# A change to a kernel

A Trainium2 kernel in Tile. Each change is traced through the code before it is run; then its result is given, and at the end why.

## The inputs

From the reference program:

~~~python
kernel_name = 'mk_adj_resnorm_d2_adj_256_4917a7'
_drawn_inputs = setup_inputs
def setup_inputs(seed: int = 0):
    np.random.seed(seed)
    _w = jnp.asarray
    def _rec_inputs():
        import jax
        import jax.numpy as jnp
        _gk = jax.random.key(seed)
        x = -0.0002928 + 1 * jax.random.normal(jax.random.fold_in(_gk, 1), (8, 2048, 256), jnp.float32)
        _a = jax.random.bernoulli(jax.random.fold_in(_gk, 2), 0.00390625, (2048, 2048))
        _a = jnp.logical_or(_a, jnp.swapaxes(_a, -1, -2))
        _a = jnp.logical_or(_a, jnp.eye(2048, dtype=bool))
        adj = _a.astype(jnp.int32)
        return x, adj
    x, adj = _rec_inputs()
    def _L0_gnn_setup():
        import jax, jax.numpy as jnp
        import numpy as np
        ALPHA = 0.2
        NEG_INF = -1000000000000.0
        key = jax.random.key(seed)
        k1, k2, k3, k4, k5 = jax.random.split(key, 5)
        B, N, C_in, C_out = (8, 2048, 256, 256)
        inp = jax.random.normal(k1, (B, N, C_in), dtype=jnp.float32)
        adj = jax.random.randint(k2, (N, N), 0, 2, dtype=jnp.int32)
        limit = 1.414 * np.sqrt(6.0 / (C_in + C_out))
        W1 = jax.random.uniform(k3, (C_in, C_out), jnp.float32, -limit, limit)
        W2 = jax.random.uniform(k4, (C_in, C_out), jnp.float32, -limit, limit)
        W3 = jax.random.uniform(k5, (C_in, C_out), jnp.float32, -limit, limit)
        return {'inp': inp, 'adj': adj, 'W1': W1, 'W2': W2, 'W3': W3}
    _L0_gnn_all = _L0_gnn_setup()
    _L0_gnn_in = {k: v for k, v in _L0_gnn_all.items() if k in ('W1', 'W2', 'W3', )}
    del _L0_gnn_all
    def _L1_gnn_setup():
        import jax, jax.numpy as jnp
        import numpy as np
        IN_DIM = 256
        OUT_DIM = 64
        NUM_HEADS = 4
        ALPHA = 0.2
        NEG_INF = -9000000000000000.0
        key = jax.random.key(seed)
        k1, k2, k3, k4 = jax.random.split(key, 4)
        B, N = (4, 2048)
        h = jax.random.normal(k1, (B, N, IN_DIM), dtype=jnp.float32)
        adj = jax.random.randint(k2, (N, N), 0, 2, dtype=jnp.int32)
        W = jax.random.normal(k3, (IN_DIM, NUM_HEADS * OUT_DIM), dtype=jnp.float32) * (1.0 / np.sqrt(IN_DIM))
        a = jax.random.normal(k4, (2 * OUT_DIM,), dtype=jnp.float32) * (1.0 / np.sqrt(2 * OUT_DIM))
        return {'h': h, 'adj': adj, 'W': W, 'a': a}
    _L1_gnn_all = _L1_gnn_setup()
    _L1_gnn_in = {k: v for k, v in _L1_gnn_all.items() if k in ('W', 'a', )}
    del _L1_gnn_all
    return {
        "x": x,
        "adj": adj,
        "L0_gnn_W1": _L0_gnn_in["W1"],
        "L0_gnn_W2": _L0_gnn_in["W2"],
        "L0_gnn_W3": _L0_gnn_in["W3"],
        "L1_gnn_W": _L1_gnn_in["W"],
        "L1_gnn_a": _L1_gnn_in["a"],
    }
def setup_inputs(seed=0):
    import zlib
    import numpy as np
    out = dict(_drawn_inputs(seed))
    spreads = {}
    factors = {}
    for name, (base, spread) in spreads.items():
        noise = np.random.default_rng([zlib.crc32(name.encode()), seed]).standard_normal(out[name].shape)
        drawn = base * np.exp(spread * noise) if base else spread * noise
        out[name] = jnp.asarray(drawn.astype(out[name].dtype))
    for name, factor in factors.items():
        out[name] = (out[name] * factor).astype(out[name].dtype)
    return out
~~~

## The kernel

This version passes the check below. Parts that the changes do not touch are left out, as marked.

~~~python
import math
from collections import deque
from contextlib import ExitStack
from functools import partial
from heapq import heappop, heappush
import concourse.bass as bass
import concourse.tile as tile
from concourse import mybir
from concourse.bass import ts
from concourse.masks import make_identity
from concourse._compat import with_exitstack
F32 = mybir.dt.float32
BF16 = mybir.dt.bfloat16
I32 = mybir.dt.int32
I16 = mybir.dt.int16
I8 = mybir.dt.int8
AF = mybir.ActivationFunctionType
ALU = mybir.AluOpType
AX = mybir.AxisListType
PSUM = bass.MemoryType.PSUM
AT = bass.IndirectOffsetOnAxis
P = 128
ALPHA = 0.2
EPS = 1e-5
H = 4
D = 64
MASKED = -127.0
DOWN = 2.0**-60
UP = 2.0**60
LOWEST = -3.0e38
SLOTS = (36, 24, 22, 21, 20, 19, 19, 18, 17, 17, 16, 15, 15, 14, 13, 12)
CHUNK = 2
RING = 16
SPLIT = 16
LEAD = 5
LATE = 6
SLACK = 9
AHEAD = 2
BLOCKS = 24
SHARE = 5
FAR = float(2**16)
class Weights:
    def __init__(self, nc, const, tmp, ps_tile, w1, w2, w3, wq, a, C, tag):
        KC = C // P
        self.ident = const.tile([P, P], F32, tag="ident", name=f"{tag}ident")
        make_identity(nc, self.ident)
        self.mhalf = const.tile([P, 1], F32, tag="mhalf", name=f"{tag}mhalf")
        nc.gpsimd.memset(self.mhalf, -0.5)
        self.roots = const.tile([P, 2], F32, tag="roots", name=f"{tag}roots")
        nc.gpsimd.memset(self.roots[:, 0:1], EPS)
        nc.gpsimd.memset(self.roots[:, 1:2], -math.log(2.0) / 3.0)
        self.w3 = const.tile([P, KC, C], F32, tag="w3", name=f"{tag}w3_sb")
        self.sqs = const.tile([P, KC, C + 3 * H], F32, tag="wqs", name=f"{tag}wqs")
        self.wqs = self.sqs[:, :, H:]
        self.A = const.tile([P, KC, C], F32, tag="A", name=f"{tag}A")
        a_bc = const.tile([P, 2 * D], F32, tag="a_bc", name=f"{tag}a_bc")
        w12 = tmp.tile([P, 2, KC, C], F32, tag="t", name=f"{tag}w12")
        for t, src in ((w12[:, 0], w1), (w12[:, 1], w2), (self.w3, w3)):
            nc.scalar.dma_start(t, src.rearrange("(k p) d -> p k d", p=P))
        nc.scalar.dma_start(self.wqs[:, :, :C], wq.rearrange("(k p) d -> p k d", p=P))
        nc.scalar.dma_start(a_bc, a.rearrange("(o d) -> o d", o=1).to_broadcast([P, 2 * D]))
        self.given = w12, a_bc
        self.of = nc, tmp, ps_tile, C, tag
    def products(self):
        nc, tmp, ps_tile, C, tag = self.of
        w12, a_bc = self.given
        KC = C // P
        wT = tmp.tile([P, 2, KC, C], F32, tag="t", name=f"{tag}wT")
# ... lines 69 to 88 left out
        for k in range(KC):
            for j in range(2):
                prod = tmp.tile([P, H, D], F32, tag="t", name=f"{tag}wa_{k}_{j}")
# ... lines 92 to 101 left out
    def rows_of(self, nc, const, j, C):
        self.wd = const.tile([P, C // P, P], F32, tag="wd", name="wd")
        nc.gpsimd.memset(self.wd, 0.0)
        for k in range(C // P):
            nc.vector.tensor_copy(
                self.wd[:, k, :].rearrange("p (h r) -> p h r", h=H)[:, :, 0],
                self.wqs[:, k, C + (1 - j) * H : C + (2 - j) * H],
            )
@with_exitstack
def fast_path(
    ctx: ExitStack,
    tc: tile.TileContext,
    x: bass.AP,
    adj: bass.AP,
    w1: bass.AP,
    w2: bass.AP,
    w3: bass.AP,
    wq: bass.AP,
    a: bass.AP,
    out: bass.AP,
    flag: bass.AP,
):
    nc = tc.nc
    B, N, C = x.shape
    NT = N // P
    KC = C // P
    HB = B // 2
    HC = HB * C
    MOST = 2 + max(SPLIT - 1, SLOTS[0] // 2)
    HG = HB * H
    HW = HC // 2
    CD = C + H
    QW = 2 * CD
    offs = [sum(SLOTS[:t]) for t in range(NT)]
    total = sum(SLOTS)
    const = ctx.enter_context(tc.tile_pool(name="const", bufs=1))
    ring = ctx.enter_context(tc.tile_pool(name="ring", bufs=RING))
    xop = ctx.enter_context(tc.tile_pool(name="xown", bufs=2))
    xrp = ctx.enter_context(tc.tile_pool(name="xres", bufs=3))
    gp = ctx.enter_context(tc.tile_pool(name="g", bufs=2))
    wp = ctx.enter_context(tc.tile_pool(name="wide", bufs=4))
    qp = ctx.enter_context(tc.tile_pool(name="q", bufs=1))
    hsp = ctx.enter_context(tc.tile_pool(name="hs", bufs=1))
    ep = ctx.enter_context(tc.tile_pool(name="e", bufs=3))
    dp = ctx.enter_context(tc.tile_pool(name="diag", bufs=4))
    sp = ctx.enter_context(tc.tile_pool(name="small", bufs=4))
    ps = ctx.enter_context(tc.tile_pool(name="ps", bufs=4, space=PSUM))
    psa = ctx.enter_context(tc.tile_pool(name="psa", bufs=4, space=PSUM))
    def ps_tile(name):
        return ps.tile([P, 512], F32, tag="ps", name=name)
    def acc_tile(name):
        return psa.tile([P, 512], F32, tag="acc", name=name)
    def ring_tile(name):
        return ring.tile([P, CHUNK * 2 * QW], F32, tag="ring", name=name)
    def wide_tile(name):
        return wp.tile([P, 2 * QW], F32, tag="t", name=name)
    def gather(dst, table, index):
        nc.gpsimd.indirect_dma_start(
            out=dst, out_offset=None, in_=table, in_offset=AT(ap=index, axis=0),
            bounds_check=table.shape[0] - 1, oob_is_err=False,
        )
    def scatter(group, table, index, src):
        nc.gpsimd.engine_nop()
        ins = nc.gpsimd.indirect_dma_start(
            out=table, out_offset=AT(ap=index, axis=0), in_=src, in_offset=None
        )
        tc.declare_no_dep(ins.ins, group=group, reason="no row is written twice")
        tc.add_to_no_dep_group(group, ins.ins)
    xg = [tc.dram_tile([N, HC], F32, name=f"xg_{h}") for h in range(2)]
    edges = tc.dram_tile([N, N], I16, name="edges")
    x1s = [tc.dram_tile([N, HC], F32, name=f"x1s_{h}") for h in range(2)]
    qg = [tc.dram_tile([N, 2 * QW], F32, name=f"qg_{h}") for h in range(2)]
    own_d = [tc.dram_tile([N, HG], F32, name=f"own_{h}") for h in range(2)]
# ... lines 175 to 177 left out
    setup.__enter__()
    w = Weights(nc, const, wp, ps_tile, w1, w2, w3, wq, a, C, "")
    ident = w.ident
    twice = const.tile([P, 64], F32, tag="twice", name="twice")
    nc.vector.tensor_tensor(twice, ident[:, :64], ident[:, 64:], ALU.add)
    adjs = []
    for it in range(NT):
# ... lines 185 to 187 left out
    count = xrp.tile([P, N], I16, tag="xr", name="count")
    nc.gpsimd.iota(count, pattern=[[1, N]], base=1, channel_multiplier=0)
    ids = const.tile([P, NT], F32, tag="ids", name="ids")
# ... lines 191 to 193 left out
    meta = gp.tile([P, NT, 8], F32, tag="g", name="meta")
    nc.gpsimd.memset(meta, 0.0)
    ones = const.tile([P, P], F32, tag="ones", name="ones")
    nc.gpsimd.memset(ones, 1.0)
    deg = const.tile([P, NT], F32, tag="deg", name="deg")
    junk = hsp.tile([P, N], BF16, tag="hs", name="junk")
    def numbered(r):
        v = r.bitcast(I16)[:, :N]
        nc.vector.scalar_tensor_tensor(v, r[:, :N].bitcast(I32), 0.0, count, ALU.is_gt, ALU.mult)
        return v
# ... lines 204 to 211 left out
    key = const.tile([P, NT], F32, tag="key", name="key")
    nc.vector.scalar_tensor_tensor(key, deg, float(N), ids, ALU.mult, ALU.subtract)
    nkey = const.tile([P, NT], F32, tag="nkey", name="nkey")
# ... lines 215 to 227 left out
    rank = const.tile([P, NT], F32, tag="rank", name="rank")
    ranki = const.tile([P, NT], I32, tag="ranki", name="ranki")
    sign = const.tile([P, NT // 2], F32, tag="sign", name="sign")
# ... lines 231 to 250 left out
    w.products()
    metas = wide_tile("metas")[:NT, : P * 8]
    nc.scalar.dma_start(metas, meta_d.rearrange("(t p) n -> t (p n)", p=P))
    ranked = const.tile([P, 2, NT], F32, tag="ranked", name="ranked")
    for i in range(2):
        pm = ps_tile(f"ps_meta_{i}")[:, :NT]
        nc.tensor.transpose(
            pm, metas.rearrange("t (p n) -> t n p", n=8)[:, i, :], ident[:NT, :NT]
        )
        nc.vector.tensor_copy(ranked[:, i, :], pm)
    order = const.tile([P, NT], I32, tag="order", name="order")
    nc.vector.tensor_copy(order, ranked[:, 0, :])
    degs = ranked[:, 1, :]
    orderR = const.tile([P, NT, 2], I32, tag="orderR", name="orderR")
    orderP = const.tile([P, NT, 2], I32, tag="orderP", name="orderP")
    half = const.tile([P, NT, 2], F32, tag="half", name="half")
    oidx = const.tile([P, 2, 2, NT, 2], I32, tag="oidx", name="oidx")
    idx = const.tile([P, total], I32, tag="idx", name="idx")
    neg = const.tile([P, total], F32, tag="neg", name="neg")
    nc.vector.tensor_scalar(
        half.rearrange("p t r -> p (t r)"),
        ids[:, 0:1].to_broadcast([P, 2 * NT]), 63.5, None, ALU.is_gt,
    )
    for r in range(2):
        rr = slice(64 * r, 64 * r + 64)
        pr = ps_tile(f"ps_half_{r}")[:, :NT]
        for c in range(2):
            nc.tensor.matmul(
                pr[64 * c : 64 * c + 64],
                lhsT=ident[rr, rr],
                rhs=ranked[rr, 0, :],
                start=True,
                stop=True,
                tile_position=(64 * r, 64 * c),
            )
        nc.vector.tensor_copy(orderR[:, :, r], pr)
    nc.vector.scalar_tensor_tensor(orderP, orderR, 2.0, half, ALU.mult, ALU.add)
    setup.__exit__(None, None, None)
    ctx.enter_context(tc.manual_schedule(engines={mybir.EngineType.Pool}))
    def checks():
        worst = wide_tile("worst")[:, :P]
        nc.gpsimd.memset(worst, 0.0)
        bad = const.tile([P, NT + 3], F32, tag="bad", name="bad")
        found, known = bad[:, NT + 1 : NT + 2], bad[:, NT + 2 : NT + 3]
        nc.vector.tensor_scalar(bad[:, :NT], degs, 0.5, None, ALU.is_lt)
        listless = wide_tile("listless")[:, :total]
        nc.vector.tensor_scalar(listless, neg, 0.0, 0.0, ALU.is_lt, ALU.add, accum_out=found)
        nc.vector.tensor_reduce(known, degs, AX.X, ALU.add)
        nc.vector.tensor_tensor(known, known, found, ALU.add)
        nc.vector.tensor_scalar(bad[:, NT : NT + 1], known, float(total), None, ALU.not_equal)
        nc.vector.tensor_reduce(worst[:, 0:1], bad[:, : NT + 1], AX.X, ALU.max)
        yield
        pb = ps_tile("ps_bad")
        nc.tensor.transpose(pb[:, :P], worst, ident)
        yield
        most = const.tile([P, 1], F32, tag="most", name="most")
        nc.vector.tensor_reduce(most[0:1, :], pb[0:1, :P], AX.X, ALU.max)
        nc.vector.tensor_copy(flag, most[0:1, :])
        yield
        nc.vector.scalar_tensor_tensor(half, half, 2.0 * N, orderR, ALU.mult, ALU.add)
        for h in range(2):
            for j in range(2):
                nc.vector.tensor_scalar(
                    oidx[:, h, j], half, float((h * HB + j) * N), None, ALU.add
                )
    up = list(range(NT))[::-1]
    def statistics(y, name):
        st = sp.tile([P, 2, nc.vector.BN_STATS_DIM], F32, tag="st", name=f"st_{name}")
        for i in range(2):
            nc.vector.bn_stats(st[:, i, :], y[:, 2 * i : 2 * i + 2, :].rearrange("p b c -> p c b"))
            yield
        mv = st.rearrange("p i (b s) -> p (i b) s", s=3)
        return mv[:, :, 1], mv[:, :, 2]
    def root(mv, name):
        _, var = mv
        z = sp.tile([P, HB], F32, tag="z", name=f"z_{name}", bufs=2)
        nc.scalar.activation(z, var, AF.Ln, bias=w.roots[:, 0:1], scale=1.0 / C)
        nc.scalar.activation(z, z, AF.Exp, bias=w.roots[:, 1:2], scale=-0.5)
        return z
    def factors(mv, z, name):
        mean, var = mv
        rstd = sp.tile([P, HB], F32, tag="rstd", name=f"rstd_{name}")
        nc.vector.scalar_tensor_tensor(rstd, z, 1.0 / C, z, ALU.mult, ALU.mult)
        nc.vector.scalar_tensor_tensor(rstd, var, EPS * C, rstd, ALU.add, ALU.mult)
        nc.vector.scalar_tensor_tensor(
            rstd, rstd, 3.0 * 2.0 ** (-2.0 / 3.0), z, ALU.subtract, ALU.mult, reverse0=True
        )
        nmr = sp.tile([P, HB], F32, tag="nmr", name=f"nmr_{name}")
        nc.vector.scalar_tensor_tensor(nmr, mean, -1.0, rstd, ALU.mult, ALU.mult)
        return rstd, nmr
    def normalise(dst, y, b, rstd, nmr):
        nc.scalar.activation(
            dst[:, b, :], y[:, b, :], AF.Identity,
            bias=nmr[:, b : b + 1], scale=rstd[:, b : b + 1],
        )
    def due(distance, stage, *args):
        heappush(events, (clock[0] + distance, len(stamps), partial(stage, *args)))
        stamps.append(None)
    def turn(src, name, i, dst):
        pt = ps_tile(f"ps_t_{name}_{i}")
        for j in range(4):
            nc.tensor.transpose(pt[:, ts(j, P)], src[:, ts(4 * i + j, P)], ident)
        due(2, nc.scalar.copy, dst[:, ts(i, 512)], pt)
    def project(srcT, weight, name, i, distance, evict):
        pp = ps_tile(f"ps_p_{name}_{i}")
        for j in range(2):
            for k in range(KC):
                nc.tensor.matmul(
                    pp[:, ts(j, C)],
                    lhsT=srcT[:, ts((2 * i + j) * KC + k, P)],
                    rhs=weight[:, k, :],
                    start=(k == 0),
                    stop=(k == KC - 1),
                )
        due(distance, evict, i, pp)
    class Unit:
        def __init__(self, layer, h, t):
            self.layer, self.h, self.t = layer, h, t
            self.K = SLOTS[t]
            self.name = f"{layer}_{h}_{t}"
            n = self.K
            if layer == 0 and n >= SPLIT:
                n = CHUNK * ((n + 2) // (2 * CHUNK))
            elif n > RING * CHUNK * 3 // 4:
                n = -(-n // 2)
            self.parts = [(0, n), (n, self.K - n)][: 1 if n == self.K else 2]
            self.chunks = [[] for _ in self.parts]
            self.p = [None] * len(self.parts)
            self.ps = [None] * len(self.parts)
            self.m, self.s, self.diags = [], [], []
            self.xo = None
            self.ready = False
    scored, tabled = [0], [0]
    late = deque()
    events, stamps = [], []
    clock = [0]
    credits = [RING]
    jobs = deque()
    def chunk_job(u, i, c):
        k0, K = u.parts[i]
        n = min(CHUNK, K - c * CHUNK)
        r = ring_tile(f"s_{u.name}_{i}_{c}")
        table = (xg, qg)[u.layer][u.h]
        rows = r[:, : CHUNK * table.shape[1]].rearrange("p (s w) -> p s w", s=CHUNK)
        for s in range(n):
            o = offs[u.t] + k0 + c * CHUNK + s
            gather(rows[:, s, :], table[:, :], idx[:, o : o + 1])
        u.chunks[i].append((rows, n, clock[0]))
    def pump():
        while jobs and credits[0] > 0 and jobs[0][0]():
            credits[0] -= 1
            jobs.popleft()[1]()
    listed = [False] * NT
    loaded = {}
    def list_job(t):
        r = ring_tile(f"nb_{t}")
        if t in up[:3]:
            gather(r[:, :N].bitcast(I32), adj, order[:, t : t + 1])
        else:
            gather(r.bitcast(I16)[:, :N], edges[:, :], order[:, t : t + 1])
        loaded[t] = r
    def neighbours(t):
        K, o = SLOTS[t], offs[t]
        while t not in loaded:
            yield
        at = clock[0] + 4
        while clock[0] < at:
            yield
        v = loaded[t].bitcast(I16)[:, :N]
# ... lines 420 to 422 left out
        some = sp.tile([P, 8 * BLOCKS], F32, tag="some", name=f"some_{t}", bufs=1)
# ... lines 424 to 429 left out
        m = sp.tile([P, 40], F32, tag="m", name=f"m_{t}", bufs=2)
# ... lines 431 to 436 left out
        far = sp.tile([P, 40], F32, tag="far", name=f"far_{t}", bufs=2)[:, :K]
# ... lines 438 to 440 left out
        )
        listed[t] = True
    def own_rows(u):
        u.xo = xop.tile([P, HC], F32, tag="xo", name=f"xo_{u.name}")
        gather(u.xo, xg[u.h][:, :], order[:, u.t : u.t + 1])
    def before0(u):
        if u.xo is None:
            own_rows(u)
        xo = u.xo
        u.xr = xrp.tile([P, 2, HW], F32, tag="xr", name=f"xr_{u.name}")
        for r in range(2):
            for c in range(2):
                nc.sync.dma_start(
                    u.xr[64 * c : 64 * c + 64, r, :], xo[64 * r : 64 * r + 64, ts(c, HW)]
                )
        for _ in range(4):
            yield
        xT = wide_tile(f"xT_{u.name}")
        for i in range(2):
            turn(xo, f"x_{u.name}", i, xT)
            yield
        for _ in range(3):
            yield
        while scored[0] < u.index - 1:
            yield
        u.g = gp.tile([P, HC], F32, tag="g", name=f"g_{u.name}")
        for i in range(2):
            project(
                xT, w.A, f"g_{u.name}", i, 2,
                lambda i, pp: nc.scalar.copy(u.g[:, ts(i, 512)], pp),
            )
            yield
        yield
        yield
        yield
        u.ready = True
    def logits0(u):
        while not u.ready:
            yield 0
        for i, (k0, K) in enumerate(u.parts):
            n, o = f"{u.name}_{i}", offs[u.t] + k0
            last = i == len(u.parts) - 1
            if i == 0:
                both = ep.tile([P, 2, HB, MOST], F32, tag="e", name=f"e_{n}")
            e = both[:, i, :, : 1 + K + 1]
            for k in range(K):
                c, s = divmod(k, CHUNK)
                while len(u.chunks[i]) <= c:
                    yield 0
                while clock[0] < u.chunks[i][c][2] + 3:
                    yield 0
                rows = u.chunks[i][c][0]
                for b in range(HB):
                    jt = sp.tile([P, C], BF16, tag="j", name=f"j_{n}_{k}_{b}", bufs=4)
                    nc.vector.tensor_tensor_reduce(
                        out=jt,
                        in0=rows[:, s, ts(b, C)],
                        in1=u.g[:, ts(b, C)],
                        scale=1.0,
                        scalar=0.0,
                        op0=ALU.mult,
                        op1=ALU.add,
                        accum_out=e[:, b, 1 + k : 2 + k],
                    )
                yield 1
            p = e[:, :, 1 : 1 + K]
            nc.vector.scalar_tensor_tensor(p, p, ALPHA, p, ALU.mult, ALU.max)
            nc.vector.tensor_tensor(
                p, p, neg[:, o : o + K].unsqueeze(1).to_broadcast([P, HB, K]), ALU.add
            )
            v = p
            if i:
                v = e[:, :, : 1 + K]
                nc.vector.tensor_copy(e[:, :, 0], u.m[0])
            m = sp.tile([P, HG], F32, tag="m1", name=f"m_{n}")[:, :HB]
            u.m.append(m)
            nc.vector.tensor_reduce(m, v, AX.X, ALU.max)
            nc.vector.tensor_tensor(
                v, v, m.unsqueeze(2).to_broadcast([P, HB, v.shape[2]]), ALU.subtract
            )
            due(2, nc.scalar.activation, v, v, AF.Exp)
            due(4, weights0, u, i, K, e, m)
            yield 0
    def weights0(u, i, K, e, m):
        p = v = e[:, :, 1 : 1 + K]
        sm = sp.tile([P, HG], F32, tag="s1", name=f"s_{u.name}_{i}")[:, :HB]
# ... lines 527 to 540 left out
    def spread_shares(u, e):
        fs = sp.tile([P, 2, 2], F32, tag="f0", name=f"f0_{u.name}", bufs=2)
# ... lines 543 to 556 left out
    def shares(u, G):
        f = sp.tile([P, 2, HG], F32, tag="f", name=f"f_{u.name}", bufs=1)[:, :, :G]
        top = sp.tile([P, HG], F32, tag="top", name=f"top_{u.name}", bufs=1)[:, :G]
# ... lines 560 to 568 left out
        fs = sp.tile([P, 2, 2, HG // 2], F32, tag="fs", name=f"fs_{u.name}", bufs=1)
# ... lines 570 to 603 left out
    def diagonals():
        for u in units[: 2 * NT]:
            for i, (k0, K) in enumerate(u.parts):
                while u.p[i] is None:
                    yield 0
                for k in range(K):
                    diag = dp.tile([P, HB, 64], F32, tag="dg", name=f"dg_{u.name}_{i}_{k}")
                    for b in range(HB):
                        nc.scalar.activation(
                            diag[:, b, :], twice, AF.Copy, scale=u.p[i][:, b, k : k + 1]
                        )
                    u.diags.append(diag)
                    yield 1
    def sums0(u):
        u.accs = []
        for i, (k0, K) in enumerate(u.parts):
            acc = None
            for k in range(K):
                while len(u.diags) <= k0 + k:
                    yield 0
                if acc is None:
                    acc = [acc_tile(f"acc_{u.name}_{i}_{r}") for r in range(2)]
                c, s = divmod(k, CHUNK)
# ... lines 627 to 630 left out
                if i == 1 and k == 4:
                    u.hs = hsp.tile([P, HC], F32, tag="hs", name=f"hs_{u.name}")
                    for r in range(2):
                        for j in range(2):
                            nc.scalar.activation(
                                u.hs[:, ts(2 * r + j, C)], u.accs[0][r][:, ts(j, C)], AF.Copy,
                                scale=u.fs[:, r, j : j + 1],
                            )
                yield 1
            u.accs.append(acc)
    def after0(u):
        h, t, n = u.h, u.t, u.name
        def whole():
            if len(u.parts) == 2:
                for r in range(2):
                    v = u.hs[:, ts(r, HW)]
                    nc.vector.tensor_tensor(v, v, u.accs[1][r], ALU.add)
            else:
                u.hs = hsp.tile([P, HC], F32, tag="hs", name=f"hs_{u.name}")
                for r in range(2):
                    nc.scalar.copy(u.hs[:, ts(r, HW)], u.accs[0][r])
        def turn_h(i):
            if i == 0:
                u.hT = wide_tile(f"hT_{n}")
            turn(u.hs, f"h_{n}", i, u.hT)
        def project_h(i):
            if i == 0:
                u.y = wide_tile(f"y0_{n}")[:, :HC]
                u.yb = u.y.rearrange("p (b c) -> p b c", b=HB)
                u.st = sp.tile([P, 2, nc.vector.BN_STATS_DIM], F32, tag="st", name=f"st_{n}")
            project(u.hT, w.w3, f"h_{n}", i, 3, residual)
        def residual(i, pp):
            nc.vector.scalar_tensor_tensor(
                u.y[:, ts(i, 512)], pp, 0.0, u.xr[:, i, :], ALU.max, ALU.add
            )
            nc.vector.bn_stats(
                u.st[:, i, :], u.yb[:, 2 * i : 2 * i + 2, :].rearrange("p b c -> p c b")
            )
            if i == 1:
                mv = u.st.rearrange("p i (b s) -> p (i b) s", s=3)
                u.mv = mv[:, :, 1], mv[:, :, 2]
                due(2, roots)
        def roots():
            u.z = root(u.mv, n)
            due(2, scales)
        def scales():
            u.scales = factors(u.mv, u.z, n)
            due(2, norms, 0)
            due(3, norms, 2)
        def norms(b0):
            for b in (b0, b0 + 1):
                normalise(u.yb, u.yb, b, *u.scales)
            if b0:
                nc.sync.dma_start(x1s[h][ts(t, P), :], u.y)
                due(2, turn_x, 0)
                due(3, turn_x, 1)
        def turn_x(i):
            if i == 0:
                u.x1T = wide_tile(f"x1T_{n}")
            turn(u.y, f"x1_{n}", i, u.x1T)
            due(4, queries, i)
        def queries(r):
            if r == 0:
                u.qrow = qp.tile([P, 2, QW + 2 * H], F32, tag="q", name=f"q_{n}")
            for j in range(2):
                i = 2 * r + j
                pq = ps_tile(f"ps_q_{n}_{i}")
                for k in range(KC):
                    nc.tensor.matmul(
                        pq[:, : C + 2 * H],
                        lhsT=u.x1T[:, ts(i * KC + k, P)],
                        rhs=w.sqs[:, k, j * H : j * H + CD + H],
                        start=(k == 0),
                        stop=(k == KC - 1),
                    )
                due(
                    2, nc.scalar.copy, u.qrow[:, r, ts(j, CD + H)], pq[:, : CD + H]
                )
            if r == 1:
                due(3, own_terms)
        def own_terms():
            for c in range(2):
                for j in range(2):
                    nc.sync.dma_start(
                        own_d[h][ts(t, P), ts(2 * c + j, H)].rearrange("(r p) g -> p r g", r=2),
                        u.qrow[64 * c : 64 * c + 64, :, j * (QW + H) : j * (QW + H) + H],
                    )
            late.append((clock[0] + 4, store))
        def store():
            for r in range(2):
                scatter(
                    f"q{h}",
                    qg[h].rearrange("n (q c) -> (n q) c", q=2),
                    orderP[:, t, r : r + 1],
                    u.qrow[:, r, H : H + QW],
                )
            tabled[0] += 1
        split = len(u.parts) == 2
        at = 4 if split else 2
        due(at, whole)
        for i in range(2):
            due(at + 2 + i, turn_h, i)
            due(at + 7 + i, project_h, i)
    def before1(u):
        h, t = u.h, u.t
        u.own = sp.tile([P, HG], F32, tag="own", name=f"own_{u.name}")
        nc.sync.dma_start(u.own, own_d[h][ts(t, P), :])
        u.ready = True
        yield
    def logits1(u):
        while not u.ready:
            yield 0
        for i, (k0, K) in enumerate(u.parts):
            n, o = f"{u.name}_{i}", offs[u.t] + k0
            wide = [P, K, HG]
            so = u.own.rearrange("p (b g) -> p b g", b=HB)
            e = ep.tile(wide, F32, tag="e", name=f"e_{n}")
            for c in range(-(-K // CHUNK)):
                while len(u.chunks[i]) <= c:
                    yield 0
                while clock[0] < u.chunks[i][c][2] + 5:
                    yield 0
                rows, ns, _ = u.chunks[i][c]
                nc.vector.tensor_tensor(
                    e[:, c * CHUNK : c * CHUNK + ns, :].rearrange("p s (b g) -> p s b g", b=HB),
                    rows[:, :ns, :].rearrange("p s (b w) -> p s b w", b=HB)[:, :, :, C:],
                    so.unsqueeze(1).to_broadcast([P, ns, HB, H]),
                    ALU.add,
                )
# ... lines 760 to 766 left out
            m = sp.tile([P, HG], F32, tag="m1", name=f"m1_{n}")
# ... lines 768 to 771 left out
            yield 0
            pw = ps_tile(f"p_{n}")[:, : K * HG].rearrange("p (k c) -> p k c", k=K)
            sm = sp.tile([P, HG], F32, tag="s1", name=f"s1_{n}")
            nc.vector.tensor_reduce(sm, p.rearrange("p k c -> p c k"), AX.X, ALU.add)
# ... lines 776 to 788 left out
    def sums1(u):
        u.xr = xrp.tile([P, 2, HW], F32, tag="xr", name=f"xr_{u.name}")
# ... lines 791 to 826 left out
    def after1(u):
# ... lines 828 to 857 left out
        yield
        yb = y.rearrange("p (b c) -> p b c", b=HB)
        mv = yield from statistics(yb, n)
        def store(o):
            for r in range(2):
                for j in range(2):
                    scatter(
                        "out",
                        out.rearrange("b n c -> (b n) c"),
                        oidx[:, h, j, t, r : r + 1],
                        o[:, 2 * r + j, :],
                    )
        rstd, nmr = factors(mv, root(mv, n), n)
        o = wide_tile(f"o_{n}")[:, :HC].rearrange("p (b c) -> p b c", b=HB)
        yield
        for b in range(HB):
            normalise(o, yb, b, rstd, nmr)
            if b % 2 == 1:
                yield
        late.append((clock[0] + LATE, lambda: store(o)))
    units = [Unit(0, h, t) for h in range(2) for t in up]
    mixed = up[:8] + up[15:] + up[8:15]
    units += [Unit(1, 0, t) for t in mixed] + [Unit(1, 1, t) for t in mixed[::-1]]
    for j, u in enumerate(units):
        if j == 0:
            for t in up[:3]:
                jobs.append((lambda: True, lambda t=t: list_job(t)))
        elif j + 2 < NT:
            t = up[j + 2]
            jobs.append((lambda: True, lambda t=t: list_job(t)))
        for i, (k0, K) in enumerate(u.parts):
            for c in range(-(-K // CHUNK)):
                jobs.append(
                    (
                        lambda u=u: listed[u.t] and (u.layer == 0 or tabled[0] >= NT * (u.h + 1)),
                        lambda u=u, i=i, c=c: chunk_job(u, i, c),
                    )
                )
    for j, u in enumerate(units):
        u.index = j
    before = (before0, before1)
    logits = (logits0, logits1)
    sums = (sums0, sums1)
    ahead = [0.0]
    def all_logits():
        for u in units:
            yield from logits[u.layer](u)
            scored[0] += 1
    stream = all_logits()
    drawing, drawn = diagonals(), [0]
    queues = [deque() for _ in range(3)]
    starts, ends, lists = queues
    def tick(limit):
        pump()
        while late and late[0][0] <= clock[0]:
            late.popleft()[1]()
        while events and events[0][0] <= clock[0]:
            heappop(events)[2]()
        if drawn[0] < AHEAD:
            drawn[0] += next(drawing, 0)
        for _ in range(2):
            if ahead[0] < limit:
                ahead[0] += next(stream, 0)
        for queue in queues:
            for _ in range(min(len(queue), 2)):
                if queue and next(queue[0], queue) is queue:
                    queue.popleft()
        clock[0] += 1
    ordered = tc.manual_schedule(
        engines={mybir.EngineType.DVE, mybir.EngineType.Activation, mybir.EngineType.PE}
    )
    ordered.__enter__()
    for t in up[:3]:
        lists.append(neighbours(t))
    for u in units[:3]:
        starts.append(before[u.layer](u))
    for j, u in enumerate(units):
        begun = False
        if 0 < j and j + 2 < NT:
            lists.append(neighbours(up[j + 2]))
        if j == NT:
            ends.append(checks())
        if j == 2 * NT:
            ordered.__exit__(None, None, None)
        ends_of = [u.K - k0 - K for k0, K in u.parts]
        follow = [K for _, K in u.parts[1:]] + [units[min(j + 1, len(units) - 1)].parts[0][1]]
        while len(ends) > 1:
            tick(0)
        if 2 <= j < 10:
            b, i = divmod(j - 2, 2)
            n = ts(i, N // 2)
            nc.gpsimd.dma_start(xg[1][n, ts(b, C)], x[HB + b, n])
        if j + 3 < 2 * NT:
            own_rows(units[j + 3])
        left = float(u.K)
        for share in sums[u.layer](u):
            ahead[0] -= share
            drawn[0] -= share if u.layer == 0 else 0
            left -= share
            i = next(i for i, end in enumerate(ends_of) if left > end or end == 0)
            tick(follow[i] + (SLACK if u.layer == 0 else left - ends_of[i] + LEAD))
            if not begun and left <= u.K / 2 and j + 3 < len(units):
                begun = True
                v = units[j + 3]
                starts.append(before[v.layer](v))
        if u.layer == 0:
            after0(u)
        else:
            ends.append(after1(u))
    while any(queues) or late or events:
        tick(0)
@with_exitstack
def general_path(
    ctx: ExitStack,
    tc: tile.TileContext,
    x: bass.AP,
    adj: bass.AP,
    w1: bass.AP,
    w2: bass.AP,
    w3: bass.AP,
    wq: bass.AP,
    a: bass.AP,
    out: bass.AP,
):
    nc = tc.nc
    B, N, C = x.shape
    NT = N // P
    KC = C // P
    NCH = N // 512
    const = ctx.enter_context(tc.tile_pool(name="gconst", bufs=1))
    maskp = ctx.enter_context(tc.tile_pool(name="gmask", bufs=1))
    xp = ctx.enter_context(tc.tile_pool(name="gxrow", bufs=NT))
    widep = ctx.enter_context(tc.tile_pool(name="gwide", bufs=2 * H))
    valp = ctx.enter_context(tc.tile_pool(name="gval", bufs=1))
    tp = ctx.enter_context(tc.tile_pool(name="gt", bufs=4))
    ptp = ctx.enter_context(tc.tile_pool(name="gpT", bufs=2))
    ep = ctx.enter_context(tc.tile_pool(name="gepi", bufs=2))
    sp = ctx.enter_context(tc.tile_pool(name="gsmall", bufs=8))
    ps = ctx.enter_context(tc.tile_pool(name="gps", bufs=3, space=PSUM))
    psa = ctx.enter_context(tc.tile_pool(name="gpsa", bufs=2, space=PSUM))
    def ps_tile(name):
        return ps.tile([P, 1024], F32, tag="ps", name=name)
    def wide_tile(name):
        return widep.tile([P, N], F32, tag="wide", name=name)
# ... lines 1002 to 1004 left out
    ident = w.ident
    mask = maskp.tile([P, NT, N], I8, tag="mask", name="gmask")
    for it in range(NT):
        t = tp.tile([P, N], I32, tag="t", name=f"gadj_{it}")
        nc.scalar.dma_start(t, adj[ts(it, P), :])
        nc.vector.tensor_scalar(mask[:, it, :], t, 0.0, MASKED, ALU.is_le, ALU.mult)
    def batch(b):
        xrows = []
        for it in range(NT):
            t = xp.tile([P, C], F32, tag="x", name=f"gx_{it}")
            nc.sync.dma_start(t, x[b, ts(it, P), :])
            xrows.append(t)
        def transpose_rows(dst, name):
            for g in range(NT // 4):
                pt = ps_tile(f"gps_x_{name}_{g}").rearrange("p (k n) -> p k n", k=KC)
                for j in range(4):
                    for k in range(KC):
                        nc.tensor.transpose(
                            pt[:, k, ts(j, P)], xrows[4 * g + j][:, ts(k, P)], ident
                        )
                nc.vector.tensor_copy(dst[0][:, ts(g, 512)], pt[:, 0, :])
                nc.scalar.copy(dst[1][:, ts(g, 512)], pt[:, 1, :])
        def transpose_p(t, name):
            pT = ptp.tile([P, NT, P], F32, tag="pT", name=f"gpT_{name}")
            for half in range(2):
                pt = ps_tile(f"gps_t_{name}_{half}").rearrange("p (j n) -> p j n", n=P)
                for j in range(8):
                    nc.tensor.transpose(pt[:, j, :], t[:, ts(half * 8 + j, P)], ident)
                nc.scalar.copy(pT[:, ts(half, 8), :], pt)
            return pT
        def masked_max(t, it, name):
            mx = sp.tile([P, 1], F32, tag="mx", name=f"gmx_{name}")
# ... lines 1037 to 1046 left out
            nm = sp.tile([P, 1], F32, tag="nm", name=f"gnm_{name}")
            nc.vector.tensor_scalar_mul(nm, mx, -1.0)
            return nm
        def layernorm(y, dst, name):
            st = sp.tile([P, nc.vector.BN_STATS_DIM], F32, tag="st", name=f"gst_{name}")
            nc.vector.bn_stats(st, y)
            mv = sp.tile([P, nc.vector.BN_AGGR_DIM], F32, tag="mv", name=f"gmv_{name}")
            nc.vector.bn_aggr(mv, st)
            rstd = sp.tile([P, 1], F32, tag="rstd", name=f"grstd_{name}")
            nc.gpsimd.tensor_scalar_add(rstd, mv[:, 1:2], EPS)
            nc.gpsimd.tensor_tensor(rstd, rstd, w.mhalf, ALU.pow)
            nc.vector.tensor_scalar(dst, y, mv[:, 0:1], rstd, ALU.subtract, ALU.mult)
        xT = [wide_tile(f"gxT_{k}") for k in range(KC)]
# ... lines 1060 to 1074 left out
        h3 = valp.tile([P, NT, C], F32, tag="val", name="gh3")
# ... lines 1076 to 1087 left out
        for it in range(NT):
            t = tp.tile([P, N], F32, tag="t", name=f"gt0_{it}")
# ... lines 1090 to 1103 left out
            sm = sp.tile([P, 1], F32, tag="sm0", name=f"gsm0_{it}")
            nc.scalar.activation(t, t, AF.Exp, bias=nm, accum_out=sm)
            pT = transpose_p(t, f"0_{it}")
            acc = psa.tile([P, 512], F32, tag="acc", name=f"gacc0_{it}")[:, :C]
# ... lines 1108 to 1111 left out
            rs = sp.tile([P, 1], F32, tag="rs0", name=f"grs0_{it}")
            nc.vector.reciprocal(rs, sm)
            u = ep.tile([P, C], F32, tag="u", name=f"gu0_{it}")
            nc.scalar.activation(u, acc, AF.Relu, scale=rs)
            y = ep.tile([P, C], F32, tag="y", name=f"gy0_{it}")
            nc.vector.tensor_tensor(y, u, xrows[it], ALU.add)
            layernorm(y, xrows[it], f"0_{it}")
        xT = [wide_tile(f"gx1T_{k}") for k in range(KC)]
        transpose_rows(xT, "1")
        dT = tp.tile([P, N], F32, tag="t", name="gdT")
# ... lines 1122 to 1133 left out
        q = valp.tile([P, NT, C], F32, tag="val", name="gq")
        s = sp.tile([P, NT, H], F32, tag="s", name="gs", bufs=1)
# ... lines 1136 to 1156 left out
        for it in range(NT):
            sm = sp.tile([P, H], F32, tag="sm1", name=f"gsm1_{it}")
            acc = psa.tile([P, 512], F32, tag="acc", name=f"gacc1_{it}")[:, :C]
            for h in range(H):
                t = tp.tile([P, N], F32, tag="t", name=f"gt1_{it}_{h}")
# ... lines 1162 to 1175 left out
            rs = sp.tile([P, H], F32, tag="rs1", name=f"grs1_{it}")
            nc.vector.reciprocal(rs, sm)
            u = ep.tile([P, C], F32, tag="u", name=f"gu1_{it}")
# ... lines 1179 to 1184 left out
            n = ep.tile([P, C], F32, tag="n", name=f"gn_{it}")
            nc.vector.tensor_scalar_min(n, u, 0.0)
            nc.scalar.activation(n, n, AF.Exp)
            y = ep.tile([P, C], F32, tag="y", name=f"gy1_{it}")
# ... lines 1189 to 1206 left out
):
    nc = tc.nc
    flagp = ctx.enter_context(tc.tile_pool(name="flag", bufs=1))
    flag = flagp.tile([1, 1], I32, tag="flag", name="flag")
# ... lines 1211 to 1216 left out
_INS = ["x", "adj", "L0_gnn_W1", "L0_gnn_W2", "L0_gnn_W3", "L1_gnn_W", "L1_gnn_a"]
def kernel(**inputs):
# ... lines 1219 to 1225 left out
    for name in _INS:
        v = _np.ascontiguousarray(inputs[name])
        arrays[f"in_{name}_dram"] = v
        args.append(
            nc.dram_tensor(
# ... lines 1231 to 1234 left out
    args.append(nc.dram_tensor("out_0_dram", shape, F32, kind="ExternalOutput").ap())
# ... lines 1236 to 1240 left out
~~~

## The check

Each version is built for the chip and then run in the instruction-level simulator with its race detector on. The run must end, and the outputs must be finite and agree with the reference within bounds. A version can fail by a data race, a semaphore race, a deadlock, NaN or inf, wrong values, a read of memory that it has not written, or a refusal by the build. The simulator fills memory that was never written with NaN and refuses most reads of bytes that still belong to an earlier tile. Tile gives a tile its slot at its first write; tiles of one tag take their slots in the order in which the code first writes them, while other ready work may be reordered; a deadlock over slots is found when the kernel is built. The race detector takes semaphore waits and drains, with what follows from them, as order. Queue order serves between TensorE's matmuls and transposes, except in the row-tile case below; on another engine it does not order a compute instruction's write after an earlier compute instruction's read, whatever the distance. It also counts as data races, when nothing orders them, two engines on one PSUM bank and 32-partition quadrant, reads included; two matmuls from different row tiles of one tiling mode into one bank and quadrant; and two Pool instructions in which different Q7 cores both read or both write the same 16 partitions, the cores being counted from each operand's start partition. A wait on an engine's compute instruction covers its earlier compute instructions. Most reads of SBUF or PSUM bytes last written under another tensor's name are refused, padding included.

## Change 1, to the kernel above

~~~diff
--- before.py
+++ after.py
@@ -136,8 +136,8 @@
     total = sum(SLOTS)
     const = ctx.enter_context(tc.tile_pool(name="const", bufs=1))
     ring = ctx.enter_context(tc.tile_pool(name="ring", bufs=RING))
-    xop = ctx.enter_context(tc.tile_pool(name="xown", bufs=2))
-    xrp = ctx.enter_context(tc.tile_pool(name="xres", bufs=3))
+    xop = ctx.enter_context(tc.tile_pool(name="xown", bufs=1))
+    xrp = ctx.enter_context(tc.tile_pool(name="xres", bufs=4))
     gp = ctx.enter_context(tc.tile_pool(name="g", bufs=2))
     wp = ctx.enter_context(tc.tile_pool(name="wide", bufs=4))
     qp = ctx.enter_context(tc.tile_pool(name="q", bufs=1))
@@ -289,7 +289,7 @@
     ctx.enter_context(tc.manual_schedule(engines={mybir.EngineType.Pool}))
     def checks():
         worst = wide_tile("worst")[:, :P]
-        nc.gpsimd.memset(worst, 0.0)
+        nc.vector.memset(worst, 0.0)
         bad = const.tile([P, NT + 3], F32, tag="bad", name="bad")
         found, known = bad[:, NT + 1 : NT + 2], bad[:, NT + 2 : NT + 3]
         nc.vector.tensor_scalar(bad[:, :NT], degs, 0.5, None, ALU.is_lt)
@@ -346,23 +346,25 @@
     def due(distance, stage, *args):
         heappush(events, (clock[0] + distance, len(stamps), partial(stage, *args)))
         stamps.append(None)
-    def turn(src, name, i, dst):
-        pt = ps_tile(f"ps_t_{name}_{i}")
-        for j in range(4):
-            nc.tensor.transpose(pt[:, ts(j, P)], src[:, ts(4 * i + j, P)], ident)
-        due(2, nc.scalar.copy, dst[:, ts(i, 512)], pt)
-    def project(srcT, weight, name, i, distance, evict):
-        pp = ps_tile(f"ps_p_{name}_{i}")
-        for j in range(2):
-            for k in range(KC):
-                nc.tensor.matmul(
-                    pp[:, ts(j, C)],
-                    lhsT=srcT[:, ts((2 * i + j) * KC + k, P)],
-                    rhs=weight[:, k, :],
-                    start=(k == 0),
-                    stop=(k == KC - 1),
-                )
-        due(distance, evict, i, pp)
+    def turn(src, name, dst):
+        for i in range(2):
+            pt = ps_tile(f"ps_t_{name}_{i}")
+            for j in range(4):
+                nc.tensor.transpose(pt[:, ts(j, P)], src[:, ts(4 * i + j, P)], ident)
+            due(2, nc.scalar.copy, dst[:, ts(i, 512)], pt)
+    def project(srcT, weight, name, distance, evict):
+        for i in range(2):
+            pp = ps_tile(f"ps_p_{name}_{i}")
+            for j in range(2):
+                for k in range(KC):
+                    nc.tensor.matmul(
+                        pp[:, ts(j, C)],
+                        lhsT=srcT[:, ts((2 * i + j) * KC + k, P)],
+                        rhs=weight[:, k, :],
+                        start=(k == 0),
+                        stop=(k == KC - 1),
+                    )
+            due(distance + i, evict, i, pp)
     class Unit:
         def __init__(self, layer, h, t):
             self.layer, self.h, self.t = layer, h, t
@@ -379,7 +381,7 @@
             self.ps = [None] * len(self.parts)
             self.m, self.s, self.diags = [], [], []
             self.xo = None
-            self.ready = False
+            self.ready = self.turned = False
     scored, tabled = [0], [0]
     late = deque()
     events, stamps = [], []
@@ -444,8 +446,8 @@
         u.xo = xop.tile([P, HC], F32, tag="xo", name=f"xo_{u.name}")
         gather(u.xo, xg[u.h][:, :], order[:, u.t : u.t + 1])
     def before0(u):
-        if u.xo is None:
-            own_rows(u)
+        while u.xo is None:
+            yield
         xo = u.xo
         u.xr = xrp.tile([P, 2, HW], F32, tag="xr", name=f"xr_{u.name}")
         for r in range(2):
@@ -456,23 +458,18 @@
         for _ in range(4):
             yield
         xT = wide_tile(f"xT_{u.name}")
-        for i in range(2):
-            turn(xo, f"x_{u.name}", i, xT)
-            yield
-        for _ in range(3):
+        turn(xo, f"x_{u.name}", xT)
+        u.turned = True
+        for _ in range(4):
             yield
         while scored[0] < u.index - 1:
             yield
         u.g = gp.tile([P, HC], F32, tag="g", name=f"g_{u.name}")
-        for i in range(2):
-            project(
-                xT, w.A, f"g_{u.name}", i, 2,
-                lambda i, pp: nc.scalar.copy(u.g[:, ts(i, 512)], pp),
-            )
+        project(
+            xT, w.A, f"g_{u.name}", 2, lambda i, pp: nc.scalar.copy(u.g[:, ts(i, 512)], pp)
+        )
+        for _ in range(5):
             yield
-        yield
-        yield
-        yield
         u.ready = True
     def logits0(u):
         while not u.ready:
@@ -649,16 +646,14 @@
                 u.hs = hsp.tile([P, HC], F32, tag="hs", name=f"hs_{u.name}")
                 for r in range(2):
                     nc.scalar.copy(u.hs[:, ts(r, HW)], u.accs[0][r])
-        def turn_h(i):
-            if i == 0:
-                u.hT = wide_tile(f"hT_{n}")
-            turn(u.hs, f"h_{n}", i, u.hT)
-        def project_h(i):
-            if i == 0:
-                u.y = wide_tile(f"y0_{n}")[:, :HC]
-                u.yb = u.y.rearrange("p (b c) -> p b c", b=HB)
-                u.st = sp.tile([P, 2, nc.vector.BN_STATS_DIM], F32, tag="st", name=f"st_{n}")
-            project(u.hT, w.w3, f"h_{n}", i, 3, residual)
+        def turn_h():
+            u.hT = wide_tile(f"hT_{n}")
+            turn(u.hs, f"h_{n}", u.hT)
+        def project_h():
+            u.y = wide_tile(f"y0_{n}")[:, :HC]
+            u.yb = u.y.rearrange("p (b c) -> p b c", b=HB)
+            u.st = sp.tile([P, 2, nc.vector.BN_STATS_DIM], F32, tag="st", name=f"st_{n}")
+            project(u.hT, w.w3, f"h_{n}", 3, residual)
         def residual(i, pp):
             nc.vector.scalar_tensor_tensor(
                 u.y[:, ts(i, 512)], pp, 0.0, u.xr[:, i, :], ALU.max, ALU.add
@@ -682,13 +677,12 @@
                 normalise(u.yb, u.yb, b, *u.scales)
             if b0:
                 nc.sync.dma_start(x1s[h][ts(t, P), :], u.y)
-                due(2, turn_x, 0)
-                due(3, turn_x, 1)
-        def turn_x(i):
-            if i == 0:
-                u.x1T = wide_tile(f"x1T_{n}")
-            turn(u.y, f"x1_{n}", i, u.x1T)
-            due(4, queries, i)
+                due(2, turn_x)
+        def turn_x():
+            u.x1T = wide_tile(f"x1T_{n}")
+            turn(u.y, f"x1_{n}", u.x1T)
+            due(4, queries, 0)
+            due(6, queries, 1)
         def queries(r):
             if r == 0:
                 u.qrow = qp.tile([P, 2, QW + 2 * H], F32, tag="q", name=f"q_{n}")
@@ -715,7 +709,7 @@
                         own_d[h][ts(t, P), ts(2 * c + j, H)].rearrange("(r p) g -> p r g", r=2),
                         u.qrow[64 * c : 64 * c + 64, :, j * (QW + H) : j * (QW + H) + H],
                     )
-            late.append((clock[0] + 4, store))
+            late.append((clock[0] + 1, store))
         def store():
             for r in range(2):
                 scatter(
@@ -728,9 +722,8 @@
         split = len(u.parts) == 2
         at = 4 if split else 2
         due(at, whole)
-        for i in range(2):
-            due(at + 2 + i, turn_h, i)
-            due(at + 7 + i, project_h, i)
+        due(at + 2, turn_h)
+        due(at + 6, project_h)
     def before1(u):
         h, t = u.h, u.t
         u.own = sp.tile([P, HG], F32, tag="own", name=f"own_{u.name}")
@@ -898,7 +891,7 @@
     before = (before0, before1)
     logits = (logits0, logits1)
     sums = (sums0, sums1)
-    ahead = [0.0]
+    ahead, opened, owned = [0.0], [0], [0]
     def all_logits():
         for u in units:
             yield from logits[u.layer](u)
@@ -908,6 +901,10 @@
     queues = [deque() for _ in range(3)]
     starts, ends, lists = queues
     def tick(limit):
+        m = owned[0]
+        if m < min(opened[0] + 4, 2 * NT) and (m == 0 or units[m - 1].turned):
+            own_rows(units[m])
+            owned[0] += 1
         pump()
         while late and late[0][0] <= clock[0]:
             late.popleft()[1]()
@@ -947,8 +944,7 @@
             b, i = divmod(j - 2, 2)
             n = ts(i, N // 2)
             nc.gpsimd.dma_start(xg[1][n, ts(b, C)], x[HB + b, n])
-        if j + 3 < 2 * NT:
-            own_rows(units[j + 3])
+        opened[0] = j
         left = float(u.K)
         for share in sums[u.layer](u):
             ahead[0] -= share
~~~

### Trace

1. The hunks, in order.
- Pools: `xown` (tag "xo") goes from 2 slots to 1, `xres` (tag "xr") from 3 to 4.
- `checks`: the memset of `worst` (tag "t") moves from Pool to VectorE.
- `turn` emits both halves in one call: two "ps" tiles, both copies at `due(2, ...)`. `project` does likewise, evictions at `distance + i`.
- `Unit` gains `turned`.
- `before0` waits for `u.xo`, turns once, sets `turned`, projects once.
- `after0`: `turn_h`, `project_h`, `turn_x` lose their index; `queries` at 4 and 6; `store` at +1; `project_h` at `at + 6`.
- `tick` issues `own_rows(units[m])`; the main loop only sets `opened[0]`.

2. SBUF. An "xo" tile is [128, HC], HC = 4·256 = 1024 fp32, 4096 B per partition. An "xr" tile is [128, 2, 512] fp32, 4096 B; `count` is 2048 int16, 4096 B too. One slot goes, one comes: the net change is 0 B. PSUM stays at 4 + 4 banks.

3. `worst`. A VectorE fp32 memset into SBUF is legal. Its later neighbour on that engine, `tensor_reduce(worst[:, 0:1], ...)`, writes the same tile, and Tile tracks that dependency. All 128 columns are written before the transpose reads them.

4. One "xo" slot: can the gather of unit m be traced ahead of readers of m−1? The readers of `xo` are four sync DMAs into `u.xr` and eight transposes. `u.turned = True` follows all twelve, and `tick` tests `units[m - 1].turned`. Pool, in manual order, may block on that release; what it waits for (transposes, their "ps" slots, the "xr" slot) is traced earlier. Termination: `before0(m-1)` is appended at the middle of unit m−4, where `opened` = m−4 and m−1 < m holds, so its `xo` is permitted. Units 0–2 start with `opened` = 0. The cap `2 * NT` = 32 keeps layer 1 out. The generator waits resolve.

5. Is `xg[1]` complete before unit 16 gathers from it? The eight DMAs are issued at j = 2..9. Unit 16 needs 16 < `opened` + 4, so j ≥ 13. Writers precede the read. The fill of `xg[0]` is not among the printed loop's lines; the first gather moves only to tick 0.

6. "xr" slots. `u.xr` is first written in `before0(j+3)`, during the second half of unit j, and last read by `residual(1)`. Live then: j, j+1, j+2, j+3, plus j−1 if its residual is not yet traced. With the old count this looks like 4 tiles on 3 slots, but `tick` steps only `queue[0]`, and `before0(v)` sits in `while scored[0] < u.index - 1`, so `before0(v+1)` begins only once logits of v−2 are done. In unit j logits run a unit or so ahead, so j+3 begins late in unit j. The extra slot only loosens this.

7. Trace order of each producer and reader, with T the calling tick. Events run before the queues in a tick.
- `before0`: two yields per tick, so four yields put `project` at T+2 in the queue stage; both `xT` copies are due T+2 in the event stage, earlier. If the turn falls on a first `next`, four yields still reach the first `next` of T+2.
- `g`: project at T, evictions T+2 and T+3. Five yields set `ready` at T+2 (project on a first `next`) or T+3. In the first case the stream sees `ready` at T+3, after that tick's events have traced eviction 1. Closed, with no margin.
- `turn_h` at at+2, copies at+4, `project_h` at+6; `residual` at+9, at+10.
- `turn_x` at T+2, after `norms(2)`; copies T+4; `queries` T+6, T+8. Copies of `qrow` land 2 after `queries(1)`, `own_terms` 3 after, `store` 4 after. Every read follows its write.

8. "ps" pressure, four slots. With E the end of a unit, offsets from at: turn_h holds 2 tiles over 2..4; project_h 2 over 6..9/10; roots 12, scales 14, norms 16 and 17, turn_x 2 tiles over 19..21; queries 2 over 23..25 and 25..27. At tick 25 the copies due from tick 23 were stamped later than `queries(1)`, stamped at 19, so `queries(1)` is traced first: four tiles are live at that point, all four slots.

9. Does anything else hold a slot at offset 25? Unit lengths are about K ticks: 12, 13, 14, 15, 15 for units 0–4, all unsplit, at = 2. For unit u, offset 25 is E_u+27. Unit u+1 ends at E_u+K'; its project_h holds tiles over K'+8..K'+12, its turn_x over K'+21..K'+23. With K' = 15 (u = 2): project over 23..27, `residual(1)` at 27. That event was stamped at tick 23 by project_h; `queries(1)` of u was stamped at E_u+21, so it pops first. At tick 27 the order is `queries(1)`, then `residual(1)` and the copies of `queries(0)`. Live when `queries(1)` writes: pp1 of u+1, two pq tiles from `queries(0)`, and two new ones: five.

10. Is five a deadlock? The fifth write is on PE and waits for a release by `residual(1)` (VectorE) or a `qrow` copy (ScalarE). Those depend on earlier PE work and on earlier instructions of their own engines, none of which needs the fifth tile, since its readers are due two ticks later. PE stalls, then proceeds. A cycle needs an earlier VectorE or ScalarE instruction waiting on later PE work; trace order makes data waits point backwards, so only slot waits can point forwards.

11. Forward slot waits on tag "t" (four slots) and "q" (one). `qrow` of u is first written at offset 25 and released by `store` at 29; units are at least 12 apart, so "q" is free. Tag "t": `hT` lives 4..6, `y` 9..19, `x1T` 21..25, per unit; `xT` lives from its copies until `project`. With spacing 12, `y` of u+1 spans 21..31, `x1T` of u 21..25, `hT` of u+2 28..30, `hT` of u+1 16..18 beside `y` of u. The peak is two or three from `after0`, plus one `xT`, plus `worst` and `listless` at j = 16. In `checks`, `listless` has no printed reader and `worst` lives two yields. The new memset makes VectorE, in manual order, take the slot for `worst`; if four were live it would block ahead of work that frees them. At j = 16, unit 15 has K = 36 and unit 14 ended long before, so only `xT` is live then. No cycle forms.

12. Combined case: PE stalled on a fifth "ps" tile while the releasing ScalarE copy waits on a "t" slot that later PE work frees. The copies into `xT` are first writes; at E_u+27 live "t" tiles are `x1T` (read by the stalled `queries(1)`), `y` of u+1, one `xT`, `hT` of u+2 not before K'+K''+6 ≥ 31. That is three, so a slot is free. `add_slot`, `sums0`, `weights0` and `neighbours` are partly left out; their "ps" use is not counted.

13. Weighing. No step reached a failure. The riskiest new access is the single-slot `xo` gather, closed by `units[m - 1].turned`; next is the read of `u.g` half 1, closed by events running before the stream. The remaining risk is a build deadlock over "ps" or "t" from tick alignments that stalls could shift. The forecast is a pass.

Verdict before the run: it passes the check (chance of passing: 62 in 100).

### Result

The version passed the check. It also gave the right result on a Trainium2 chip.

## Why change 1 passed

A near version deadlocked:

~~~text
DeadlockException: Deadlock detected!
Tile xo_0_0_14_567 (needed by I-570, InstDMACopy from kernel.py::159) is waiting for a slot of tag 'xo' of pool 'xown' (bufs=1); all of that tag's slots are held by xo_0_0_12_455.
If the tiles on a line above must be live at the same time, raise bufs= for their tag or give some of them another tag.
  line 1228, in kernel: with _tile.TileContext(nc) as tc:
~~~

From that version to this one:

~~~diff
--- before.py
+++ after.py
@@ -382,5 +382,5 @@
             self.m, self.s, self.diags = [], [], []
             self.xo = None
-            self.ready = False
+            self.ready = self.turned = False
     scored, tabled = [0], [0]
     late = deque()
@@ -447,6 +447,6 @@
         gather(u.xo, xg[u.h][:, :], order[:, u.t : u.t + 1])
     def before0(u):
-        if u.xo is None:
-            own_rows(u)
+        while u.xo is None:
+            yield
         xo = u.xo
         u.xr = xrp.tile([P, 2, HW], F32, tag="xr", name=f"xr_{u.name}")
@@ -460,4 +460,5 @@
         xT = wide_tile(f"xT_{u.name}")
         turn(xo, f"x_{u.name}", xT)
+        u.turned = True
         for _ in range(4):
             yield
@@ -891,5 +892,5 @@
     logits = (logits0, logits1)
     sums = (sums0, sums1)
-    ahead = [0.0]
+    ahead, opened, owned = [0.0], [0], [0]
     def all_logits():
         for u in units:
@@ -901,4 +902,8 @@
     starts, ends, lists = queues
     def tick(limit):
+        m = owned[0]
+        if m < min(opened[0] + 4, 2 * NT) and (m == 0 or units[m - 1].turned):
+            own_rows(units[m])
+            owned[0] += 1
         pump()
         while late and late[0][0] <= clock[0]:
@@ -940,6 +945,5 @@
             n = ts(i, N // 2)
             nc.gpsimd.dma_start(xg[1][n, ts(b, C)], x[HB + b, n])
-        if j + 3 < 2 * NT:
-            due(2, own_rows, units[j + 3])
+        opened[0] = j
         left = float(u.K)
         for share in sums[u.layer](u):
~~~

The weak place is the single "xo" slot. With `bufs=1`, tiles of that tag are first written in code order, so no reader of the tile that holds the slot may wait on a later gather. Tracing each gather after every reader of the previous tile rules that out, slot waits on other tags apart. This follows from the check's slot rule and the code. `tick` secures it: `owned[0]` walks units in order, and `units[m - 1].turned` is set only after the four DMAs into `u.xr` and the eight transposes of `turn(xo, ...)`.

The near version shows the alternative. At j = 0, `due(2, own_rows, units[j + 3])` fires at clock 2 and writes `xo_0_0_12` (unit 3). Unit 1 gathers only through `if u.xo is None: own_rows(u)`, once `before0` of unit 0 has left the head of `starts`, at least 13 yields in. So `xo_0_0_14` is written after `xo_0_0_12`, the pair the message names; I-570 is unit 1's gather, line 159 being the `indirect_dma_start` in `gather`. Unit 3's transposes are traced after unit 1's on manually ordered PE, and unit 1's need the slot, which closes the cycle. The "xr" tag closes it as well: unit 3's `u.xr` is first written after unit 1's, whose DMAs read `xo_0_0_14`. The build found it, so no program resulted.

The starting kernel also gathered unit 3 early; with `bufs=2`, the second slot likely served units 0 to 2 in turn.

The trace in hindsight. Step 4 decided it, naming `units[m - 1].turned` as the guard.

Step 7, "two yields per tick": `tick` takes `min(len(queue), 2)` steps, so one when `starts` holds a single generator. Two is the tightest case, so the ordering holds.

Step 11, "`worst` lives two yields": its last reader, the transpose, follows the first `yield`, so one.

Step 6 rested on a guess about how far the logits run ahead, and "j+3 begins late in unit j" does not follow from the wait it cites: `before0(j+2)` waits only for the logits of unit j, which for an unsplit unit are done before its sums begin. Steps 8 and 9 left out the "ps" tiles of `before0`, two for `turn` and two for `project`, so five is not shown to be the peak. Step 12 names `add_slot`, which is nowhere in the printed code. Steps 8 to 12 took unit lengths as K ticks and left the "ps" use in left-out lines uncounted. The build settles the doubt over "ps" and "t": no slot deadlock formed.

To carry over. When a pool tag is cut to one slot under manual engine order, list the order in which the code first writes that tag's tiles, start-up trips included, and check that every reader of one tile is traced before the next tile's first write.
